# Start-up of the first batch rescheduled: its residual moved to GpSimd, modulation matmuls interleaved in separate column tiles, and the Vector and Tensor orders rearranged around keys, sums and queries

A Trainium2 kernel in raw Bass, reviewed for correctness before it was run.

## The reference

~~~python
import numpy as np
import jax
import jax.numpy as jnp
def _softmax(x, axis=-1):
    return jax.nn.softmax(x, axis=axis)
def _gelu(x):
    return jax.nn.gelu(x, approximate=True)
def _silu(x):
    return jax.nn.silu(x)
def _sigmoid(x):
    return jax.nn.sigmoid(x)
def _layernorm(x, axis=-1, eps=1e-05):
    m = jnp.mean(x, axis=axis, keepdims=True)
    v = jnp.var(x, axis=axis, keepdims=True)
    return (x - m) / jnp.sqrt(v + eps)
def _scatter_add(tgt, idx, src, axis=0):
    return tgt.at[idx].add(src)
def _segment_sum(src, seg, n):
    return jax.ops.segment_sum(src, seg, n)
kernel_name = 'mk_adaln_d1_jaxref_r4_9c84b6'
def setup_inputs(seed: int=0):
    np.random.seed(seed)
    _w = jnp.asarray
    def _L0_attn_setup():
        import jax, jax.numpy as jnp
        import numpy as np
        ROPE_THETA = 10000.0
        def rope(t, rot_dim):
            S = t.shape[-2]
            half = rot_dim // 2
            inv_freq = 1.0 / ROPE_THETA ** (jnp.arange(0, rot_dim, 2, dtype=jnp.float32) / rot_dim)
            freqs = jnp.arange(S, dtype=jnp.float32)[:, None] * inv_freq[None, :]
            freqs = jnp.repeat(freqs, 2, axis=-1)
            cos, sin = (jnp.cos(freqs), jnp.sin(freqs))
            t_rot, t_pass = (t[..., :rot_dim], t[..., rot_dim:])
            x = t_rot.reshape(*t_rot.shape[:-1], half, 2)
            rh = jnp.stack([-x[..., 1], x[..., 0]], axis=-1).reshape(t_rot.shape)
            t_rot = t_rot * cos + rh * sin
            return jnp.concatenate([t_rot, t_pass], axis=-1)
        def feature_map(x):
            norm = jnp.sqrt(jnp.sum(x * x, axis=-1, keepdims=True))
            return x / jnp.maximum(norm, 1e-12)
        key = jax.random.key(seed)
        kx, kwi, kwo = jax.random.split(key, 3)
        B, S, D = (8, 1024, 512)
        scale = 0.02
        return {'X': jax.random.normal(kx, (B, S, D), dtype=jnp.float32), 'W_in': jax.random.normal(kwi, (3 * D, D), dtype=jnp.float32) * scale, 'b_in': jnp.zeros((3 * D,), dtype=jnp.float32), 'W_out': jax.random.normal(kwo, (D, D), dtype=jnp.float32) * scale, 'b_out': jnp.zeros((D,), dtype=jnp.float32)}
    _L0_attn_in = _L0_attn_setup()
    def _L0_ffn_setup():
        import jax, jax.numpy as jnp
        import numpy as np
        H = 512
        E = 64
        I = 128
        SI = 128
        TOP_K = 8
        B, T = (2, 128)
        key = jax.random.key(seed)
        ks = jax.random.split(key, 8)
        s = 0.02
        return {'h': jax.random.normal(ks[0], (B, T, H), jnp.float32), 'gate_w': jax.random.normal(ks[1], (E, H), jnp.float32) * s, 'gu_w': jax.random.normal(ks[2], (E, 2 * I, H), jnp.float32) * s, 'dp_w': jax.random.normal(ks[3], (E, H, I), jnp.float32) * s, 'sh_gate_w': jax.random.normal(ks[4], (SI, H), jnp.float32) * s, 'sh_up_w': jax.random.normal(ks[5], (SI, H), jnp.float32) * s, 'sh_down_w': jax.random.normal(ks[6], (H, SI), jnp.float32) * s, 'sh_gate1_w': jax.random.normal(ks[7], (1, H), jnp.float32) * s}
    _L0_ffn_in = _L0_ffn_setup()
    _L0_c = _w((lambda *s: np.random.randn(*s).astype(np.float32) * 0.05)(4, 512))
    _L0_wmod = _w((lambda *s: np.random.randn(*s).astype(np.float32) * 0.05)(512, 6 * 512) * 512 ** (-0.5))
    _d = {'L0_attn_X': _L0_attn_in['X'], 'L0_attn_W_in': _L0_attn_in['W_in'], 'L0_attn_b_in': _L0_attn_in['b_in'], 'L0_attn_W_out': _L0_attn_in['W_out'], 'L0_attn_b_out': _L0_attn_in['b_out'], 'L0_ffn_gate_w': _L0_ffn_in['gate_w'], 'L0_ffn_gu_w': _L0_ffn_in['gu_w'], 'L0_ffn_dp_w': _L0_ffn_in['dp_w'], 'L0_ffn_sh_gate_w': _L0_ffn_in['sh_gate_w'], 'L0_ffn_sh_up_w': _L0_ffn_in['sh_up_w'], 'L0_ffn_sh_down_w': _L0_ffn_in['sh_down_w'], 'L0_ffn_sh_gate1_w': _L0_ffn_in['sh_gate1_w'], 'L0_c': _L0_c, 'L0_wmod': _L0_wmod}
    _x0 = _d['L0_attn_X']
    _d['L0_attn_X'] = jax.random.normal(jax.random.fold_in(jax.random.key(seed), 1), (4, 512, 512), dtype=_x0.dtype)
    del _x0
    return _d
def reference(L0_attn_X, L0_attn_W_in, L0_attn_b_in, L0_attn_W_out, L0_attn_b_out, L0_ffn_gate_w, L0_ffn_gu_w, L0_ffn_dp_w, L0_ffn_sh_gate_w, L0_ffn_sh_up_w, L0_ffn_sh_down_w, L0_ffn_sh_gate1_w, L0_c, L0_wmod):
    def _L0_attn_ref(X, W_in, b_in, W_out, b_out):
        import jax, jax.numpy as jnp
        import numpy as np
        ROPE_THETA = 10000.0
        def rope(t, rot_dim):
            S = t.shape[-2]
            half = rot_dim // 2
            inv_freq = 1.0 / ROPE_THETA ** (jnp.arange(0, rot_dim, 2, dtype=jnp.float32) / rot_dim)
            freqs = jnp.arange(S, dtype=jnp.float32)[:, None] * inv_freq[None, :]
            freqs = jnp.repeat(freqs, 2, axis=-1)
            cos, sin = (jnp.cos(freqs), jnp.sin(freqs))
            t_rot, t_pass = (t[..., :rot_dim], t[..., rot_dim:])
            x = t_rot.reshape(*t_rot.shape[:-1], half, 2)
            rh = jnp.stack([-x[..., 1], x[..., 0]], axis=-1).reshape(t_rot.shape)
            t_rot = t_rot * cos + rh * sin
            return jnp.concatenate([t_rot, t_pass], axis=-1)
        def feature_map(x):
            norm = jnp.sqrt(jnp.sum(x * x, axis=-1, keepdims=True))
            return x / jnp.maximum(norm, 1e-12)
        D = X.shape[-1]
        QKV = jnp.einsum('bsd,ed->bse', X, W_in) + b_in
        Q, K, V = jnp.split(QKV, 3, axis=-1)
        rot_dim = D // 2
        Q = rope(Q, rot_dim)
        K = rope(K, rot_dim)
        A = jnp.sum(feature_map(K) * V, axis=-2)
        Y = A[:, None, :] * Q
        Y = jnp.einsum('bsd,ed->bse', Y, W_out) + b_out
        return Y + X
    def _L0_ffn_ref(h, gate_w, gu_w, dp_w, sh_gate_w, sh_up_w, sh_down_w, sh_gate1_w):
        import jax, jax.numpy as jnp
        import numpy as np
        H = 512
        E = 64
        I = 128
        SI = 128
        TOP_K = 8
        B, T = (2, 128)
        Bb, Tt, Hh = h.shape
        x = h.reshape(Bb * Tt, Hh)
        N = x.shape[0]
        logits = x @ gate_w.T
        topv, topi = jax.lax.top_k(logits, TOP_K)
        rw = jax.nn.softmax(topv.astype(jnp.float32), axis=-1).astype(x.dtype)
        W = jnp.zeros((N, E), x.dtype).at[jnp.arange(N)[:, None], topi].set(rw)
        gu = jnp.einsum('nh,eih->nei', x, gu_w)
        gate, up = (gu[..., :I], gu[..., I:])
        inter = jax.nn.silu(gate) * up
        inter_w = inter * W[:, :, None]
        out = jnp.einsum('nei,ehi->nh', inter_w, dp_w)
        sh_inter = jax.nn.silu(x @ sh_gate_w.T) * (x @ sh_up_w.T)
        sh_out = sh_inter @ sh_down_w.T
        sh_g = jax.nn.sigmoid(x @ sh_gate1_w.T)
        out = out + sh_g * sh_out
        return out.reshape(Bb, Tt, Hh)
    x = L0_attn_X
    mod = (_silu(L0_c) @ L0_wmod).reshape(L0_c.shape[0], 6, 1, -1)
    sa, ca, ga, sb, cb, gb = (mod[:, 0], mod[:, 1], mod[:, 2], mod[:, 3], mod[:, 4], mod[:, 5])
    ga = (2 * (ga >= 0) - 1) * jnp.maximum(jnp.abs(ga), 0.25)
    gb = (2 * (gb >= 0) - 1) * jnp.maximum(jnp.abs(gb), 0.25)
    h = _layernorm(x, axis=-1) * (1 + ca) + sa
    x = x + ga * _L0_attn_ref(h, L0_attn_W_in, L0_attn_b_in, L0_attn_W_out, L0_attn_b_out)
    h = _layernorm(x, axis=-1) * (1 + cb) + sb
    x = x + gb * _L0_ffn_ref(h, L0_ffn_gate_w, L0_ffn_gu_w, L0_ffn_dp_w, L0_ffn_sh_gate_w, L0_ffn_sh_up_w, L0_ffn_sh_down_w, L0_ffn_sh_gate1_w)
    return x
_drawn_inputs = setup_inputs
def setup_inputs(seed=0):
    import zlib
    import numpy as np
    out = dict(_drawn_inputs(seed))
    spreads = {'L0_attn_b_in': (0.0, 0.312), 'L0_attn_b_out': (0.0, 0.35)}
    factors = {'L0_ffn_gate_w': 8.0,
     'L0_ffn_gu_w': 8.0,
     'L0_ffn_dp_w': 8.0,
     'L0_ffn_sh_gate_w': 8.0,
     'L0_ffn_sh_up_w': 8.0,
     'L0_ffn_sh_down_w': 8.0,
     'L0_ffn_sh_gate1_w': 8.0}
    for name, (base, spread) in spreads.items():
        noise = np.random.default_rng([zlib.crc32(name.encode()), seed]).standard_normal(out[name].shape)
        drawn = base * np.exp(spread * noise) if base else spread * noise
        out[name] = jnp.asarray(drawn.astype(out[name].dtype))
    for name, factor in factors.items():
        out[name] = (out[name] * factor).astype(out[name].dtype)
    return out
~~~

## The kernel before

This version passed the check below.

Parts that the change does not touch are left out, as marked.

~~~python
from contextlib import ExitStack
import numpy as np
import concourse.bass as bass
from concourse import mybir
ALU = mybir.AluOpType
ACT = mybir.ActivationFunctionType
F32 = mybir.dt.float32
BF16 = mybir.dt.bfloat16
I32 = mybir.dt.int32
U32 = mybir.dt.uint32
P = 128
BATCH = 4
SEQ = 512
D = 512
KC = D // P
TPB = SEQ // P
TOKENS = BATCH * SEQ
TILES = TOKENS // P
ROT = D // 2
HALF = ROT // 2
EXPERTS = 64
TOPK = 8
INNER = 128
EV = EXPERTS + 1
GU = 2 * INNER
WROW = KC * GU + D
WSLOTS = 4
SLOT_COLS = TOKENS // P
PAIRS = TOKENS * TOPK
XW = D + EXPERTS
EXPERT_TILES = TOKENS * TOPK // P + EXPERTS
PLAN = EXPERT_TILES + 8
ROUND = 8
AHEAD = 7
YBUFS = 4
ROUNDS = EXPERT_TILES // ROUND
assert AHEAD <= ROUND == PLAN - EXPERT_TILES
DUMMY_COL = EV * SLOT_COLS
BACK = 5
SOON = 2
FIRST_SUMS = 2 * BACK
EARLY = 2
LATE = TOPK - EARLY
BY_PE = 4
NMOD = 6
LN_EPS = 1e-5
NEG = -3.0e38
ROOT_GUESS = 1.8348545e-20
C_ID, C_TRI, C_TRI65, C_FLAT = 0, 128, 256, 256 + EV
CONSTS = C_FLAT + PLAN
PICKS = [(7, 6, 5), (4, 3), (2, 1), (0,)]
PARTS = [(1, 4), (4, 6), (6, 8), (8, 27), (27, 46), (46, EXPERTS + 1)]
PART_OF_TILE = [0, 0, 0, 1, 1, 2, 2, 5]
class Tally:
    def __init__(self, sem, start=0):
        self.sem, self.start, self.n = sem, start, 0
    def mark(self, ins):
        ins.then_inc(self.sem, 1)
        self.n += 1
        return self.start + self.n
def build(nc, x_in, w_in, b_col, b_row, w_out, b_out, gates, experts, c_t, w_mod, tables, rope_rows,
          rope_cols, out):
    slots = nc.dram_tensor("slot_table", [P * EXPERTS * SLOT_COLS, 1], I32)
    h2_rows = nc.dram_tensor("h2_rows", [TOKENS, XW], F32)
    y_rows = nc.dram_tensor("y_rows", [PAIRS, D], F32)
    h2t_kept = nc.dram_tensor("h2t_kept", [P, KC * SEQ], F32)
    mod_rows = nc.dram_tensor("mod_rows", [BATCH, NMOD * D], F32)
    ctx = ExitStack()
    with ctx:
        def sb(name, shape, dt=F32):
            return ctx.enter_context(nc.sbuf_tensor(name, shape, dt))
        def sem(name):
            return ctx.enter_context(nc.semaphore(name))
# ... lines 74 to 173 left out
        back_at = [((0, 1, 2), (9, 10, 11)), ((3, 4, 5), (12, 13, 14)), ((6, 7, 8), (23, 24, 25)),
                   ((16, 17, 18), (26, 27, 28)), ((20, 21, 22), (29, 30, 31))]
        back_half = [[(wqkv if h[0] >= 20 else front)[:, (h[0] % 20) * D:(h[0] % 20 + LATE // 2) * D]
                      .rearrange("p (k d) -> p k d", k=LATE // 2) for h in halves] for halves in back_at]
        back = [[half[:, k, :] for half in halves for k in range(LATE // 2)] for halves in back_half]
        early = ([wo[:, i, :] for i in range(4)] + [xn[:, i, :] for i in range(4)] + [h2[:, i, :] for i in range(4)]
                 + [rows_a[:, i, :] for i in range(3)] + [rows_b[:, i, :] for i in range(2)] + [bias_kv[:, i, :] for i in range(2)]
                 + [r[:, 2 * i:2 * i + 2, :].rearrange("p a c -> p (a c)") for r in (kcos, ksin) for i in range(2)]
                 + [qcos[:, :], qsin[:, :], shared_act[:, :], shared_inter[:, :]]
                 + [shared_w[:, i * D:(i + 1) * D] for i in range(3)] + [region[5][:, i * D:(i + 1) * D] for i in (2, 3)])
        early = [early[k * TILES:(k + 1) * TILES] for k in range(EARLY)]
        assert all(len(e) == TILES for e in early)
        modr = [h2[0:BATCH, 0:3, :], h2T[0:BATCH, 0:3, :]]
        bout_r = h2[0:BATCH, 3, :]
        first = [h2T[0:BATCH, 3, :], shared_inter[0:BATCH, :]]
        mod_t = [shared_w[0:BATCH, i * D:(i + 1) * D] for i in range(3)]
        bank = [ctx.enter_context(nc.psum_tensor(f"bank{i}", [P, 512], F32)) for i in range(8)]
        sum_bank = [bank[i] for i in (0, 1, 2, 3, 6)]
        QUAD = P // TPB
        mod_bank = [bank[m][0:BATCH, :] for m in (0, 1, 4)] + [bank[6][q * QUAD:q * QUAD + BATCH, :] for q in (2, 1, 0)]
        s_const = sem("s_const")
        s_cT = sem("s_cT")
        s_small = sem("s_small")
        s_wmod_part = [sem(f"s_wmod0_{k}") for k in range(KC)]
        s_wmod = [sem(f"s_wmod{i}") for i in range(NMOD)]
        s_x0 = sem("s_x0")
        s_x1 = sem("s_x1")
        s_xrest = sem("s_xrest")
        s_win = [sem("s_win_q"), sem("s_win_k"), sem("s_win_v")]
        s_att = sem("s_att")
        s_late = sem("s_late")
        s_modw = sem("s_modw")
        s_rows_a = sem("s_rows_a")
        s_rows_b = sem("s_rows_b")
        s_rows_g = sem("s_rows_g")
# ... lines 209 to 216 left out
        s_silu = sem("s_silu")
        s_mod = sem("s_mod")
        s_mod_late = sem("s_mod_late")
        s_modv = sem("s_modv")
# ... lines 221 to 224 left out
        s_v = sem("s_v")
        s_vl = sem("s_vl")
        s_va = sem("s_va")
        s_vb = sem("s_vb")
        s_vq = sem("s_vq")
        s_vc = sem("s_vc")
        s_vd = sem("s_vd")
        s_mv = sem("s_mv")
        s_xn = sem("s_xn")
        s_pres = sem("s_pres")
        s_res = sem("s_res")
        s_tpA = sem("s_tpA")
        s_hT = sem("s_hT")
        s_kv = sem("s_kv")
        s_kvr = sem("s_kvr")
        s_kro = sem("s_kro")
        s_ksq = sem("s_ksq")
        s_kvp = sem("s_kvp")
        s_rn = sem("s_rn")
        s_q = sem("s_q")
# ... lines 245 to 313 left out
        y_view = y_rows[:, :].rearrange("(g p k) d -> g p k d", p=P, k=TOPK)
        def x_at(g):
            return x[:, bass.ds(g * D, D)]
        def mod_row(m, b):
# ... lines 318 to 320 left out
        FIRST_TURN = (3, 5, 6, 7)
        LAST = BATCH - 1
        KEPT, HELD = 1, 2
# ... lines 324 to 328 left out
        HT = TPB // 2
        def finish_h2(eng, b, tiles=range(TPB)):
            eng.wait_ge(s_rows_b, 32 * (b + 1))
            eng.wait_ge(s_tpC, KC * (b + 1))
# ... lines 333 to 340 left out
        def _(sp):
            sp.dma_start(cT[:, :], c_t).then_inc(s_cT, 16)
            def load_wmod(m):
                sp.dma_start(wmod[m], w_mod[:, :, m * D:(m + 1) * D]).then_inc(s_wmod[m], 16)
            sp.dma_start(x_tiles[:, 0:TPB, :], x_view[0]).then_inc(s_x0, 16)
            for k in range(KC):
# ... lines 347 to 362 left out
            def load_rows_a(b):
                for m in range(3):
                    sp.dma_start(rows_a[:, m, :], mod_row(m, b)).then_inc(s_rows_a, 16)
            def load_rows_b(b):
                for m in range(2):
# ... lines 368 to 374 left out
            load_rows_a(0)
            sp.dma_start(x_tiles[:, TPB:2 * TPB, :], x_view[1]).then_inc(s_x1, 16)
            for m in range(3, NMOD):
                load_wmod(m)
# ... lines 379 to 387 left out
            def next_rows_a(b):
                sp.wait_ge(s_woa, KC * b)
                sp.wait_ge(s_res, TPB * b)
                load_rows_a(b)
            next_rows_a(1)
# ... lines 393 to 443 left out
            def all_landed(e):
                tiles = sp.value_load(cum_i[0:1, e:e + 1], min_val=e, max_val=EXPERT_TILES)
                for j, landed in enumerate(s_sc):
                    sp.wait_ge(landed, ((tiles + (YBUFS - 1 - j)) >> (YBUFS.bit_length() - 1)) * 16)
                    apart(sp)
            def read_early(k, groups):
# ... lines 450 to 493 left out
        def _(pool):
# ... lines 495 to 501 left out
            def scatter(b, first, last):
                pool.wait_ge(s_place, b + 1)
                for n in range(first, last):
                    put_pair(b, n // TOPK, n % TOPK, s_scat[b % 2])
            def scatter_picks(i, tiles):
                for k in PICKS[i]:
                    for n in tiles:
                        put_pair(LAST, n, k, s_scat_last[i])
            def landed(b, n):
                pool.wait_ge(s_scat[b % 2], 16 * (TOPK * TPB * (b // 2) + n))
            pool.wait_ge(s_prefill, 16)
            pool.wait_ge(s_fill, 3)
            for b in range(BATCH - 1):
                for n in range(0, TOPK * TPB, TOPK):
                    scatter(b, n, n + TOPK)
                    landed(b, n + TOPK)
            pool.wait_ge(s_place, LAST + 1)
            scatter_picks(0, range(HT))
            pool.wait_ge(s_place, LAST + 2)
            scatter_picks(0, range(HT, TPB))
            scatter_picks(1, range(TPB))
            def gather(t, s):
                if not (isinstance(t, int) and t < ROUND):
                    pool.wait_ge(s_T, t - ROUND + 1)
                    pool.wait_ge(s_wgt, t - ROUND + 1)
# ... lines 527 to 543 left out
            pool.wait_ge(s_shg, KEPT + 1)
            def first_gathers(tiles):
                for n in tiles:
                    pool.wait_ge(s_gid, n + 1)
# ... lines 548 to 573 left out
        def _(sc):
            sc.wait_ge(s_cT, 16)
            sc.activation(silu_c[:, :], cT[:, :], ACT.Silu).then_inc(s_silu, 1)
            def norm1(b):
                sc.wait_ge(s_mv, b + 1)
                if b:
                    sc.wait_ge(s_tpA, KC * b)
                    sc.wait_ge(s_res, TPB * b)
                for i in range(TPB):
                    sc.activation(xn[:, i, :], x_at(b * TPB + i), ACT.Identity, bias=shift[:, b * TPB + i:b * TPB + i + 1],
                                  scale=rstd[:, b * TPB + i:b * TPB + i + 1]).then_inc(s_xn, 1)
            def turned_h(b, part=range(KC)):
                sc.wait_ge(s_modv, 1)
                if b:
                    sc.wait_ge(s_q, KC * b)
                for c in part:
                    sc.wait_ge(s_tpA, KC * b + c + 1)
                    at = c * BATCH + b
                    sc.activation(hT[:, c, :], bank[c % 2 if b else FIRST_TURN[c]][:, :], ACT.Identity, bias=firstc[:, at:at + 1],
                                  scale=firstc[:, KC * BATCH + at:KC * BATCH + at + 1]).then_inc(s_hT, 1)
            def key_norms(b, tiles=range(TPB)):
                for i in tiles:
                    sc.wait_ge(s_kro, TPB * b + i + 1)
# ... lines 597 to 638 left out
            def turned_h2_half(b, j):
                sc.wait_ge(s_res, TPB * BATCH)
                for c in range(KC):
                    sc.wait_ge(s_tpC, KC * b + 2 * j + c // 2 + 1)
# ... lines 643 to 656 left out
            def shared_silu(b):
                sc.wait_ge(s_shg, b + 1)
                if b == KEPT:
                    sc.wait_ge(s_shi, 1)
                sc.wait_ge(s_ksq, TPB * (2 if b == 0 else BATCH))
                sc.activation(act_of[b], bank[gate_banks[b]][:, :], ACT.Silu).then_inc(s_shs, 1)
            norm1(0)
# ... lines 664 to 735 left out
        def _(ve):
            def step(t, ins):
                ve.wait_ge(t.sem, t.mark(ins))
            t0 = Tally(s_v)
            ve.memset(ones_bf[:, :], 1.0).then_inc(s_cst, 1)
            ve.memset(ones1[:, :], 1.0).then_inc(s_cst, 1)
            step(t0, ve.memset(heads[:, :], 0.0))
            for i in range(TPB):
                ve.memset(heads[i * QUAD:i * QUAD + 1, :], 1.0).then_inc(s_cst, 1)
            ve.memset(mask[:, :, 0:1], 1.0).then_inc(s_cst, 1)
            ve.memset(seen[:, TPB, :], 0.0).then_inc(s_cst, 1)
            def one_over_root(t, n, to, last, cols=slice(0, TPB)):
                step(t, ve.tensor_scalar(to.bitcast(I32), var[:, n, cols].bitcast(I32), 1, 0x7fffffff,
                                         ALU.logical_shift_right, ALU.bitwise_xor))
                step(t, ve.tensor_scalar(to, to, ROOT_GUESS, None, ALU.mult))
                for i in range(3):
                    step(t, ve.scalar_tensor_tensor(out=corr[:, n, cols], in0=to, scalar=-0.5, in1=to, op0=ALU.mult, op1=ALU.mult))
                    step(t, ve.tensor_tensor(corr[:, n, cols], corr[:, n, cols], var[:, n, cols], ALU.mult))
                    done = ve.scalar_tensor_tensor(out=to, in0=corr[:, n, cols], scalar=1.5, in1=to, op0=ALU.add, op1=ALU.mult)
                    if last is None or i < 2:
                        step(t, done)
                    else:
                        done.then_inc(last, 1)
            def stats1(b):
                t = Tally(s_vl, (2 * TPB + 13) * b)
                at = slice(b * TPB, (b + 1) * TPB)
                if b:
                    ve.wait_ge(s_mv, b)
                for i in range(TPB):
                    a = t.mark(ve.bn_stats(stats[:, i, :], x_at(b * TPB + i)))
                for i in range(TPB):
                    ve.wait_ge(s_vl, a - TPB + 1 + i)
                    apart(ve)
                    c = t.mark(ve.bn_aggr(mean_var[:, b * TPB + i, :], stats[:, i, :]))
                ve.wait_ge(s_vl, c)
                step(t, ve.tensor_scalar(var[:, 0, :], mean_var[:, at, 1], LN_EPS, None, ALU.add))
                one_over_root(t, 0, rstd[:, at], None)
                step(t, ve.tensor_tensor(std[:, at], var[:, 0, :], rstd[:, at], ALU.mult))
                ve.scalar_tensor_tensor(out=shift[:, at], in0=mean_var[:, at, 0], scalar=-1.0, in1=rstd[:, at],
                                        op0=ALU.mult, op1=ALU.mult).then_inc(s_mv, 1)
            def residual(b, tiles=range(TPB)):
                for i in tiles:
                    g = b * TPB + i
                    ve.wait_ge(s_rows_a, 48 * (b + 1))
                    ve.wait_ge(s_xn, g + 1)
                    if g:
                        ve.wait_ge(s_res, g)
                    ve.scalar_tensor_tensor(out=res_t, in0=rows_a[:, 1, :], scalar=std[:, g:g + 1], in1=xn[:, i, :],
                                            op0=ALU.add, op1=ALU.mult).then_inc(s_pres, 1)
                    ve.wait_ge(s_pres, g + 1)
                    ve.scalar_tensor_tensor(out=x_at(g), in0=res_t, scalar=mean_var[:, g, 0:1], in1=rows_a[:, 2, :],
                                            op0=ALU.add, op1=ALU.add).then_inc(s_res, 1)
            ve.wait_ge(s_x0, 16)
            stats1(0)
            ve.wait_ge(s_const, 16)
            ve.tensor_copy(tri_bf[:, :], const[:, C_TRI:C_TRI + P]).then_inc(s_cst, 1)
            ve.wait_ge(s_mod, 2)
            t0.mark(ve.tensor_copy(first[0], mod_bank[0]))
            step(t0, ve.tensor_scalar(first[1], mod_bank[1], 1.0, None, ALU.add))
            ve.nop().then_inc(s_first, 1)
            ve.wait_ge(s_modT, 1)
            ve.tensor_copy(firstc[:, :], bank[2][:, 0:2 * KC * BATCH]).then_inc(s_modv, 1)
            def away_from_zero(m, to):
                g = mod_bank[m]
                if m >= 3:
                    ve.wait_ge(s_mod_late, 3)
                else:
                    ve.wait_ge(s_mod, m + 1)
                t0.mark(ve.tensor_scalar(mod_t[0], g, 0.0, 2.0, ALU.is_ge, ALU.mult))
                step(t0, ve.tensor_scalar(mod_t[2], g, -1.0, 0.25, ALU.mult, ALU.max))
                step(t0, ve.tensor_tensor(mod_t[1], g, mod_t[2], ALU.max))
                step(t0, ve.tensor_scalar(mod_t[2], mod_t[0], -1.0, None, ALU.add))
                step(t0, ve.tensor_tensor(to, mod_t[2], mod_t[1], ALU.mult))
            away_from_zero(2, modr[0][:, 0, :])
            ve.wait_ge(s_small, 32)
            step(t0, ve.tensor_tensor(mod_t[0], bout_r, first[0], ALU.add))
            t0.mark(ve.tensor_tensor(modr[0][:, 1, :], modr[0][:, 0, :], first[1], ALU.mult))
            step(t0, ve.tensor_tensor(modr[0][:, 2, :], modr[0][:, 0, :], mod_t[0], ALU.mult))
            ve.nop().then_inc(s_modr, 1)
            VA = TPB * 6 + 11
            VQ = 4 + 1
            def keys_values(b, tiles=range(TPB)):
                for i in tiles:
                    t = Tally(s_va, VA * b + 6 * i)
                    ve.wait_ge(s_kv, 2 * TPB * b + 2 * i + 1)
                    if i or b:
                        ve.wait_ge(s_ksq, TPB * b + i)
                        ve.wait_ge(s_kvp, TPB * b + i)
                    t.mark(ve.tensor_tensor(kb, bank[2][:, :], bias_kv[:, 0, :], ALU.add))
                    ve.wait_ge(s_va, t.start + t.n)
                    ve.nop().then_inc(s_kvr, 1)
                    t.mark(ve.tensor_tensor(rope_t[:, 0:HALF], kb[:, HALF:ROT], ksin[:, i, 0:HALF], ALU.mult))
                    c = t.mark(ve.tensor_tensor(rope_t[:, HALF:ROT], kb[:, 0:HALF], ksin[:, i, HALF:ROT], ALU.mult))
                    ve.wait_ge(s_va, c)
                    step(t, ve.tensor_tensor(kb[:, 0:ROT], kb[:, 0:ROT], kcos[:, i, :], ALU.mult))
                    step(t, ve.tensor_tensor(kb[:, 0:ROT], kb[:, 0:ROT], rope_t[:, 0:ROT], ALU.add))
                    ve.nop().then_inc(s_kro, 1)
                    ve.wait_ge(s_kv, 2 * TPB * b + 2 * i + 2)
                    step(t, ve.tensor_tensor(vb, bank[3][:, :], bias_kv[:, 1, :], ALU.add))
                    ve.nop().then_inc(s_kvr, 1)
                    if i == 0 and b:
                        ve.wait_ge(s_as, b)
                    ve.tensor_tensor(kv[:, i, :], kb, vb, ALU.mult).then_inc(s_kvp, 1)
            def key_roots(b):
                t = Tally(s_va, VA * b + 6 * TPB)
                ve.wait_ge(s_ksq, TPB * (b + 1))
                step(t, ve.tensor_scalar(var[:, 2, :], ksq[:, :], 1e-24, None, ALU.max))
# ... lines 843 to 847 left out
            def rope_queries(b):
                t = Tally(s_vq, VQ * b)
                ve.wait_ge(s_qT, KC * b + 2)
                if b:
                    ve.wait_ge(s_qro, 2 * b)
                t.mark(ve.tensor_tensor(rope_q[0], qT[:, 1, :], qsin[:, :], ALU.mult))
                c = t.mark(ve.tensor_tensor(rope_q[1], qT[:, 0, :], qsin[:, :], ALU.mult))
                ve.wait_ge(s_vq, c)
                t.mark(ve.tensor_tensor(qT[:, 0, :], qT[:, 0, :], qcos[:, :], ALU.mult))
                c = t.mark(ve.tensor_tensor(qT[:, 1, :], qT[:, 1, :], qcos[:, :], ALU.mult))
                ve.wait_ge(s_vq, c)
                ve.tensor_tensor(qT[:, 0, :], qT[:, 0, :], rope_q[0], ALU.subtract).then_inc(s_qro, 1)
                ve.tensor_tensor(qT[:, 1, :], qT[:, 1, :], rope_q[1], ALU.add).then_inc(s_qro, 1)
                assert t.n == VQ - 1, t.n
            def take_sums(b):
                ve.wait_ge(s_ar, TPB * (b + 1))
                if b:
                    ve.wait_ge(s_as, b)
                ve.tensor_copy(arow[:, :], bank[7][:, :]).then_inc(s_arow, 1)
            def weigh_w_out(b):
                t = Tally(s_vq, VQ * b + VQ - 1)
                ve.wait_ge(s_as, b + 1)
                ve.wait_ge(s_rows_a, 48 * (b + 1))
                if b:
                    ve.wait_ge(s_woa, KC * b)
# ... lines 873 to 875 left out
                for k in range(KC):
                    ve.scalar_tensor_tensor(out=woa[:, k, :], in0=wo[:, k, :], scalar=asum[:, k:k + 1],
                                            in1=rows_a[:, 0, :], op0=ALU.mult, op1=ALU.mult).then_inc(s_woa, 1)
            VD = 5 + TPB
            def spots(b, at, t):
# ... lines 881 to 916 left out
            VB = 3 * TPB + 12
            def add_x(b, i, t=None):
# ... lines 919 to 923 left out
                ve.wait_ge(s_o, TPB * b + i + 1)
                ve.wait_ge(s_res, TPB * b + i + 1)
                step(t, ve.tensor_tensor(g, bank[4 + i % 2][:, :], g, ALU.add))
                ve.nop().then_inc(s_or, 1)
# ... lines 928 to 983 left out
            VC = 3 + 3 * TPB
            def choose(b):
# ... lines 986 to 998 left out
                for i in range(TPB):
                    t.mark(ve.match_replace(replaced[:, i, :], topv[:, i, :], logit[:, i, 1:EV], NEG))
                ve.wait_ge(s_vc, t.start + t.n)
                step(t, ve.tensor_tensor(mask[:, :, 1:EV], replaced[:, :, :], logit[:, :, 1:EV], ALU.not_equal))
# ... lines 1003 to 1011 left out
            def scale_down(b):
                ve.wait_ge(s_rows_g, 16 * BATCH)
                ve.wait_ge(s_shw, 16)
                ve.tensor_tensor(down_w[b], shared_w[:, KC * GU:WROW], rows_g[:, b, :], ALU.mult).then_inc(s_dw, 1)
            def shared_sum(b, tiles=range(TPB)):
                for i in tiles:
                    g = b * TPB + i
                    ve.wait_ge(s_shd, g + 1)
                    ve.scalar_tensor_tensor(out=x_at(g), in0=bank[down_banks[b][i]][:, :], scalar=gate_sh[:, g:g + 1],
                                            in1=x_at(g), op0=ALU.mult, op1=ALU.add).then_inc(s_sht, 1)
            def tokens(t, n):
                col = ve.value_load(plan[0:1, 0, bass.ds(t, 1)], min_val=0, max_val=DUMMY_COL)
                if not (isinstance(t, int) and t < ROUND):
                    ve.wait_ge(s_T, t - ROUND + 1)
                ve.tensor_scalar(gid[:, n:n + 1], tbl[:, bass.ds(col, 1)], TOPK.bit_length() - 1, None,
                                 ALU.logical_shift_right).then_inc(s_gid, 1)
            def first_tokens(tiles):
                for n in tiles:
                    ve.wait_ge(s_tbl[PART_OF_TILE[n]], 16)
                    tokens(n, n)
            ve.wait_ge(s_att, 16 * 3)
            keys_values(0)
            key_roots(0)
            residual(0)
            ve.wait_ge(s_x1, 16)
            stats1(1)
            away_from_zero(5, modr[1][:, 2, :])
            ve.wait_ge(s_mod_late, 3)
            t0.mark(ve.tensor_scalar(modr[1][:, 0, :], mod_bank[4], 1.0, None, ALU.add))
            step(t0, ve.tensor_copy(modr[1][:, 1, :], mod_bank[3]))
            ve.nop().then_inc(s_modr, 1)
            ve.wait_ge(s_late, 16 * 4)
            rope_queries(0)
            take_sums(0)
            ve.wait_ge(s_modT, 2)
            ve.tensor_copy(secondc[:, :], bank[0][:, 0:2 * KC * BATCH]).then_inc(s_modv, 1)
            weigh_w_out(0)
            ve.wait_ge(s_xrest, 16 * (BATCH - 2))
            for b in range(BATCH):
                if b + 1 < BATCH:
                    for i in range(TPB):
                        add_x(b, i)
                        if b == 1:
                            shared_sum(0, range(i, i + 1))
                        if i + 1 < TPB:
                            residual(b + 1, range(i, i + 1))
                    roots2(b)
                    keys_values(b + 1, range(0, 2))
                    residual(b + 1, range(TPB - 1, TPB))
                    if b + 2 < BATCH:
                        stats1(b + 2)
                    choose(b)
                    keys_values(b + 1, range(2, 3))
                    places(b)
                    keys_values(b + 1, range(3, 4))
                    key_roots(b + 1)
                    weights(b)
                    rope_queries(b + 1)
                    take_sums(b + 1)
                    finish_h2(ve, b, range(0, HT))
                    weigh_w_out(b + 1)
                    finish_h2(ve, b, range(HT, TPB))
                    if b == 0:
                        shared_inner(0)
                        scale_down(0)
                else:
                    tb, tc, td = Tally(s_vb, VB * b), Tally(s_vc, VC * b), Tally(s_vd, VD * b)
                    scale_down(1)
                    add_x(b, 0, tb)
# ... lines 1081 to 1143 left out
            LISTS = [(), (5,), (6,), (7, 8), (9, 10), (11, 12), (13,), (14,)]
# ... lines 1145 to 1172 left out
            take_y(used * ROUND - 1, used - 1, ROUND - 1)
            tf = Tally(s_fm)
            def late_pair(g, into):
                part = back[g % BACK]
# ... lines 1177 to 1188 left out
            for g in range(TILES):
                if g < FIRST_SUMS:
                    ve.wait_ge(s_esum, g + 1)
                else:
                    ve.wait_ge(s_pool_sum, g - FIRST_SUMS + 1)
                if g >= BACK:
                    late_pair(g, early[0])
                    ve.wait_ge(s_pre, g + 1)
                ve.wait_ge(s_ft, g + 1)
                step(tf, ve.tensor_tensor(early[0][g], early[0][g], sum_bank[g % BACK][:, :], ALU.add))
                step(tf, ve.tensor_tensor(early[0][g], early[0][g], rows_g[:, g // TPB, :], ALU.mult))
                ve.tensor_tensor(x_at(g), x_at(g), early[0][g], ALU.add).then_inc(s_fo, 1)
        @block.tensor
        def _(pe):
            pe.wait_ge(s_silu, 1)
            def modulate(m):
                if m:
                    pe.wait_ge(s_wmod[m], 16)
                for k in range(KC):
                    if m == 0:
                        pe.wait_ge(s_wmod_part[k], 16)
                    mm = pe.matmul(mod_bank[m], silu_c[:, k * BATCH:(k + 1) * BATCH], wmod[m][:, k, :],
                                   start=(k == 0), stop=(k == KC - 1))
                mm.then_inc(s_mod, 1)
            def modulate_side_by_side(ms):
                for m in ms:
                    pe.wait_ge(s_wmod[m], 16)
                for k in range(KC):
                    for m in ms:
                        q = (NMOD - 1 - m) * QUAD
                        mm = pe.matmul(mod_bank[m], silu_c[:, k * BATCH:(k + 1) * BATCH], wmod[m][:, k, :],
                                       start=(k == 0), stop=(k == KC - 1), tile_position=(0, q))
                        if k == KC - 1:
                            mm.then_inc(s_mod_late, 1)
            modulate(0)
            modulate(1)
            pe.wait_ge(s_const, 16)
            for c in range(KC):
                for i in range(TPB):
                    if c == 0:
                        pe.wait_ge(s_xn, i + 1)
                    mm = pe.transpose(bank[FIRST_TURN[c]][:, i * P:(i + 1) * P], xn[:, i, c * P:(c + 1) * P], ident)
                mm.then_inc(s_tpA, 1)
            pe.wait_ge(s_first, 1)
            for m in range(2):
                for c in range(KC):
                    at = (m * KC + c) * BATCH
                    mm = pe.transpose(bank[2][:, at:at + BATCH], first[m][:, c * P:(c + 1) * P], ident[0:BATCH, 0:BATCH])
            mm.then_inc(s_modT, 1)
            modulate(2)
            def turn_h(b, part=range(KC)):
                for c in part:
                    if c < 2 and b >= 2:
                        pe.wait_ge(s_h2T, KC * (b - 1))
                    if c < 2 and b:
                        pe.wait_ge(s_hT, KC * b)
                    if c >= 2:
                        pe.wait_ge(s_hT, KC * b + c - 1)
                    for i in range(TPB):
                        if c == 0:
                            pe.wait_ge(s_xn, TPB * b + i + 1)
                        mm = pe.transpose(bank[c % 2][:, i * P:(i + 1) * P], xn[:, i, c * P:(c + 1) * P], ident)
                    mm.then_inc(s_tpA, 1)
            def keys_values(b, *groups):
                pe.wait_ge(s_hT, KC * (b + 1))
                if b >= 2:
                    pe.wait_ge(s_sht, TPB)
                for i, j in groups or [(i, j) for i in range(TPB) for j in range(2)]:
                    if i or b:
                        pe.wait_ge(s_kvr, 2 * TPB * b + 2 * (i - 1) + j + 1)
                    for k in range(KC):
                        mm = pe.matmul(bank[2 + j][:, :], hT[:, k, i * P:(i + 1) * P],
                                       win[:, k, (j + 1) * D:(j + 2) * D], start=(k == 0), stop=(k == KC - 1))
                    mm.then_inc(s_kv, 1)
            def queries(b, part=range(KC)):
                for c in part:
                    if c < 2 and b:
                        pe.wait_ge(s_or, TPB * b)
                    if c >= 2:
                        pe.wait_ge(s_qT, KC * b + c - 1)
                    for k in range(KC):
                        mm = pe.matmul(bank[4 + c % 2][:, :], win[:, k, c * P:(c + 1) * P], hT[:, k, :],
                                       start=(k == 0), stop=(k == KC - 1))
                    mm.then_inc(s_q, 1)
            def sum_keys(b):
                pe.wait_ge(s_rn, b + 1)
                pe.wait_ge(s_kvp, TPB * (b + 1))
                if b:
                    pe.wait_ge(s_top, b)
                for i in range(TPB):
                    at = slice(i * QUAD, (i + 1) * QUAD)
                    mm = pe.matmul(bank[7][at, :], krn[:, i:i + 1].to_broadcast([P, QUAD]), kv[:, i, :], start=True, stop=True,
                                   tile_position=(0, i * QUAD))
                    mm.then_inc(s_ar, 1)
            def turn_sums(b):
                pe.wait_ge(s_arow, b + 1)
                pe.wait_ge(s_cst, 2 + TPB)
# ... lines 1286 to 1303 left out
            def turn_h2(b, part=range(KC)):
                pe.wait_ge(s_xn2, TPB * (b + 1))
                pe.wait_ge(s_hT, KC * min(b + 2, BATCH))
                if b:
                    pe.wait_ge(s_h2T, KC * b)
# ... lines 1309 to 1324 left out
            def turn_h2_half(b, j):
                pe.wait_ge(s_xn2, TPB * b + HT * (j + 1))
                pe.wait_ge(s_hT, KC * BATCH)
                pe.wait_ge(s_h2T, KC * b + KC * j)
                for c in range(KC):
# ... lines 1330 to 1343 left out
            def shared_gate_up(b, halves=range(2)):
# ... lines 1345 to 1349 left out
                if b == HELD:
                    pe.wait_ge(s_or, TPB * BATCH)
                pe.wait_ge(s_kvr, 2 * TPB * (2 if b == 0 else BATCH))
                if b == KEPT:
                    pe.wait_ge(s_sht, TPB)
# ... lines 1355 to 1359 left out
                if j == 1:
                    mm.then_inc(s_shg, 1)
            def shared_down(b, tiles=range(TPB)):
                pe.wait_ge(s_shi, b + 1)
                pe.wait_ge(s_dw, b + 1)
                for i in tiles:
                    if b == 0 and i >= 2:
                        pe.wait_ge(s_sht, i - 1)
                    if b == KEPT and i == 2:
                        pe.wait_ge(s_plan, 2)
                    if b == HELD and i >= 2:
                        pe.wait_ge(s_sht, TPB * KEPT + i - 1)
                    if b == LAST and i >= 2:
                        pe.wait_ge(s_sht, TPB * HELD + i - 1)
                    if b == LAST and i < 2:
                        pe.wait_ge(s_sht, TPB * KEPT + i + 3)
                    pe.matmul(bank[down_banks[b][i]][:, :], inter_of[b][:, i * P:(i + 1) * P], down_w[b],
                              start=True, stop=True).then_inc(s_shd, 1)
            def rank(b, tiles=range(TPB)):
                pe.wait_ge(s_woa, KC * (b + 1))
                if b:
                    pe.wait_ge(s_rd, b)
                for i in tiles:
                    pe.wait_ge(s_mask, TPB * b + i + 1)
                    o = bank[6][:, 8 + i * EV:8 + (i + 1) * EV]
                    pe.matmul(o, tri_bf[:, :], mask[:, i, :], start=True, stop=False)
                    pe.matmul(o, ones_bf[:, :], seen[:, i, :], start=False, stop=True).then_inc(s_rk, 1)
            pe.wait_ge(s_win[1], 16)
            keys_values(0, (0, 0))
            pe.wait_ge(s_win[2], 16)
            keys_values(0, *[(i, j) for i in range(TPB) for j in range(2)][1:])
            modulate_side_by_side(range(3, NMOD))
            pe.wait_ge(s_modr, 1)
            pe.wait_ge(s_win[0], 16)
            queries(0, range(0, 3))
            pe.wait_ge(s_modr, 2)
            sum_keys(0)
            queries(0, range(3, KC))
            for m in range(2):
                for c in range(KC):
                    at = (m * KC + c) * BATCH
                    mm = pe.transpose(bank[0][:, at:at + BATCH], modr[1][:, m, c * P:(c + 1) * P], ident[0:BATCH, 0:BATCH])
            mm.then_inc(s_modT, 1)
            turn_sums(0)
            pe.wait_ge(s_modv, 2)
            turn_h(1, range(0, 2))
            pe.wait_ge(s_late, 16 * 4)
            pe.wait_ge(s_cst, 5 + TPB)
            for b in range(BATCH):
                for i in range(TPB):
                    project(b, i)
                    if i == 0 and b + 1 < BATCH:
                        turn_h(b + 1, range(2, KC))
                    if b == 1:
                        shared_down(0, range(i, i + 1))
                if b == LAST:
# ... lines 1416 to 1420 left out
                    rank(b, range(HT, TPB))
                else:
                    keys_values(b + 1, (0, 0), (0, 1), (1, 0))
                    turn_h2(b, range(0, 2))
                    keys_values(b + 1, (1, 1))
                    turn_h2(b, range(2, KC))
                    keys_values(b + 1, (2, 0))
                    score(b)
                    keys_values(b + 1, (2, 1), (3, 0))
                    rank(b)
                    keys_values(b + 1, (3, 1))
                    queries(b + 1, range(0, 2))
                    sum_keys(b + 1)
                    queries(b + 1, range(2, 3))
                    turn_sums(b + 1)
                    queries(b + 1, range(3, KC))
                    if b == 0:
# ... lines 1438 to 1573 left out
def kernel(**inputs):
# ... lines 1575 to 1578 left out
    for name, a in _layout(inputs).items():
        arrays[f"in_{name}"] = a
        args.append(nc.dram_tensor(f"in_{name}", a.shape, mybir.dt.from_np(a.dtype), kind="ExternalInput").ap())
    out = nc.dram_tensor("out_dram", (TOKENS, D), F32, kind="ExternalOutput").ap()
# ... lines 1583 to 1586 left out
~~~

## The change

The change shortens the path to the first attention block. Batch 0's residual leaves the Vector engine for GpSimd, using the identity std·xn + mean = x, so three plain tensor ops suffice. The second and third modulation products run interleaved in different column tiles, and the first key matmuls start as each chunk of `hT` arrives. Batch 1's statistics fill gaps between key and value work, and the key sums and weighted `W_out` for batch 0 are produced before the queries are rotated.

~~~diff
--- before.py
+++ after.py
@@ -189,9 +189,9 @@
         mod_t = [shared_w[0:BATCH, i * D:(i + 1) * D] for i in range(3)]
         bank = [ctx.enter_context(nc.psum_tensor(f"bank{i}", [P, 512], F32)) for i in range(8)]
         sum_bank = [bank[i] for i in (0, 1, 2, 3, 6)]
         QUAD = P // TPB
-        mod_bank = [bank[m][0:BATCH, :] for m in (0, 1, 4)] + [bank[6][q * QUAD:q * QUAD + BATCH, :] for q in (2, 1, 0)]
+        mod_bank = [bank[0][0:BATCH, :], bank[1][QUAD:QUAD + BATCH, :], bank[4][0:BATCH, :]] + [bank[6][q * QUAD:q * QUAD + BATCH, :] for q in (2, 1, 0)]
         s_const = sem("s_const")
         s_cT = sem("s_cT")
         s_small = sem("s_small")
         s_wmod_part = [sem(f"s_wmod0_{k}") for k in range(KC)]
@@ -231,8 +231,9 @@
         s_vd = sem("s_vd")
         s_mv = sem("s_mv")
         s_xn = sem("s_xn")
         s_pres = sem("s_pres")
+        s_first_res = sem("s_first_res")
         s_res = sem("s_res")
         s_tpA = sem("s_tpA")
         s_hT = sem("s_hT")
         s_kv = sem("s_kv")
@@ -508,8 +509,17 @@
                     for n in tiles:
                         put_pair(LAST, n, k, s_scat_last[i])
             def landed(b, n):
                 pool.wait_ge(s_scat[b % 2], 16 * (TOPK * TPB * (b // 2) + n))
+            pool.wait_ge(s_rows_a, 48)
+            for i in range(TPB):
+                pool.wait_ge(s_xn, i + 1)
+                if i:
+                    pool.wait_ge(s_res, i)
+                pool.tensor_tensor(res_t, rows_a[:, 1, :], xn[:, i, :], ALU.mult).then_inc(s_first_res, 1)
+                pool.tensor_tensor(x_at(i), x_at(i), rows_a[:, 2, :], ALU.add).then_inc(s_first_res, 1)
+                pool.wait_ge(s_first_res, 2 * i + 2)
+                pool.tensor_tensor(x_at(i), x_at(i), res_t, ALU.add).then_inc(s_res, 1)
             pool.wait_ge(s_prefill, 16)
             pool.wait_ge(s_fill, 3)
             for b in range(BATCH - 1):
                 for n in range(0, TOPK * TPB, TOPK):
@@ -755,15 +765,18 @@
                     if last is None or i < 2:
                         step(t, done)
                     else:
                         done.then_inc(last, 1)
-            def stats1(b):
-                t = Tally(s_vl, (2 * TPB + 13) * b)
+            def stats1_of(b, t, tiles):
+                if b:
+                    ve.wait_ge(s_mv, b)
+                for i in tiles:
+                    t.mark(ve.bn_stats(stats[:, i, :], x_at(b * TPB + i)))
+            def stats1(b, t=None, tiles=range(TPB)):
+                t = t or Tally(s_vl, (2 * TPB + 13) * b)
                 at = slice(b * TPB, (b + 1) * TPB)
-                if b:
-                    ve.wait_ge(s_mv, b)
-                for i in range(TPB):
-                    a = t.mark(ve.bn_stats(stats[:, i, :], x_at(b * TPB + i)))
+                stats1_of(b, t, tiles)
+                a = t.start + t.n
                 for i in range(TPB):
                     ve.wait_ge(s_vl, a - TPB + 1 + i)
                     apart(ve)
                     c = t.mark(ve.bn_aggr(mean_var[:, b * TPB + i, :], stats[:, i, :]))
@@ -781,9 +794,9 @@
                     if g:
                         ve.wait_ge(s_res, g)
                     ve.scalar_tensor_tensor(out=res_t, in0=rows_a[:, 1, :], scalar=std[:, g:g + 1], in1=xn[:, i, :],
                                             op0=ALU.add, op1=ALU.mult).then_inc(s_pres, 1)
-                    ve.wait_ge(s_pres, g + 1)
+                    ve.wait_ge(s_pres, g - TPB + 1)
                     ve.scalar_tensor_tensor(out=x_at(g), in0=res_t, scalar=mean_var[:, g, 0:1], in1=rows_a[:, 2, :],
                                             op0=ALU.add, op1=ALU.add).then_inc(s_res, 1)
             ve.wait_ge(s_x0, 16)
             stats1(0)
@@ -813,9 +826,9 @@
             step(t0, ve.tensor_tensor(modr[0][:, 2, :], modr[0][:, 0, :], mod_t[0], ALU.mult))
             ve.nop().then_inc(s_modr, 1)
             VA = TPB * 6 + 11
             VQ = 4 + 1
-            def keys_values(b, tiles=range(TPB)):
+            def keys_values(b, tiles=range(TPB), between=None):
                 for i in tiles:
                     t = Tally(s_va, VA * b + 6 * i)
                     ve.wait_ge(s_kv, 2 * TPB * b + 2 * i + 1)
                     if i or b:
@@ -829,8 +842,10 @@
                     ve.wait_ge(s_va, c)
                     step(t, ve.tensor_tensor(kb[:, 0:ROT], kb[:, 0:ROT], kcos[:, i, :], ALU.mult))
                     step(t, ve.tensor_tensor(kb[:, 0:ROT], kb[:, 0:ROT], rope_t[:, 0:ROT], ALU.add))
                     ve.nop().then_inc(s_kro, 1)
+                    if between:
+                        between(i)
                     ve.wait_ge(s_kv, 2 * TPB * b + 2 * i + 2)
                     step(t, ve.tensor_tensor(vb, bank[3][:, :], bias_kv[:, 1, :], ALU.add))
                     ve.nop().then_inc(s_kvr, 1)
                     if i == 0 and b:
@@ -1029,24 +1044,27 @@
                 for n in tiles:
                     ve.wait_ge(s_tbl[PART_OF_TILE[n]], 16)
                     tokens(n, n)
             ve.wait_ge(s_att, 16 * 3)
-            keys_values(0)
+            t1 = Tally(s_vl, 2 * TPB + 13)
+            def first_stats(i):
+                if i >= 2:
+                    ve.wait_ge(s_x1, 16)
+                    stats1_of(1, t1, [i - 2])
+            keys_values(0, between=first_stats)
             key_roots(0)
-            residual(0)
-            ve.wait_ge(s_x1, 16)
-            stats1(1)
             away_from_zero(5, modr[1][:, 2, :])
             ve.wait_ge(s_mod_late, 3)
             t0.mark(ve.tensor_scalar(modr[1][:, 0, :], mod_bank[4], 1.0, None, ALU.add))
             step(t0, ve.tensor_copy(modr[1][:, 1, :], mod_bank[3]))
             ve.nop().then_inc(s_modr, 1)
+            take_sums(0)
+            stats1(1, t1, range(2, TPB))
             ve.wait_ge(s_late, 16 * 4)
+            weigh_w_out(0)
             rope_queries(0)
-            take_sums(0)
             ve.wait_ge(s_modT, 2)
             ve.tensor_copy(secondc[:, :], bank[0][:, 0:2 * KC * BATCH]).then_inc(s_modv, 1)
-            weigh_w_out(0)
             ve.wait_ge(s_xrest, 16 * (BATCH - 2))
             for b in range(BATCH):
                 if b + 1 < BATCH:
                     for i in range(TPB):
@@ -1200,17 +1218,18 @@
                 ve.tensor_tensor(x_at(g), x_at(g), early[0][g], ALU.add).then_inc(s_fo, 1)
         @block.tensor
         def _(pe):
             pe.wait_ge(s_silu, 1)
-            def modulate(m):
-                if m:
-                    pe.wait_ge(s_wmod[m], 16)
-                for k in range(KC):
+            def modulate(m, chunks=range(KC)):
+                for k in chunks:
                     if m == 0:
                         pe.wait_ge(s_wmod_part[k], 16)
+                    elif k == 0:
+                        pe.wait_ge(s_wmod[m], 16)
                     mm = pe.matmul(mod_bank[m], silu_c[:, k * BATCH:(k + 1) * BATCH], wmod[m][:, k, :],
-                                   start=(k == 0), stop=(k == KC - 1))
-                mm.then_inc(s_mod, 1)
+                                   start=(k == 0), stop=(k == KC - 1), tile_position=(0, QUAD if m == 1 else 0))
+                if k == KC - 1:
+                    mm.then_inc(s_mod, 1)
             def modulate_side_by_side(ms):
                 for m in ms:
                     pe.wait_ge(s_wmod[m], 16)
                 for k in range(KC):
@@ -1220,9 +1239,12 @@
                                        start=(k == 0), stop=(k == KC - 1), tile_position=(0, q))
                         if k == KC - 1:
                             mm.then_inc(s_mod_late, 1)
             modulate(0)
-            modulate(1)
+            modulate(1, range(0, 2))
+            for k in range(2):
+                modulate(2, [k])
+                modulate(1, [2 + k])
             pe.wait_ge(s_const, 16)
             for c in range(KC):
                 for i in range(TPB):
                     if c == 0:
@@ -1234,9 +1256,9 @@
                 for c in range(KC):
                     at = (m * KC + c) * BATCH
                     mm = pe.transpose(bank[2][:, at:at + BATCH], first[m][:, c * P:(c + 1) * P], ident[0:BATCH, 0:BATCH])
             mm.then_inc(s_modT, 1)
-            modulate(2)
+            modulate(2, range(2, KC))
             def turn_h(b, part=range(KC)):
                 for c in part:
                     if c < 2 and b >= 2:
                         pe.wait_ge(s_h2T, KC * (b - 1))
@@ -1249,15 +1271,18 @@
                             pe.wait_ge(s_xn, TPB * b + i + 1)
                         mm = pe.transpose(bank[c % 2][:, i * P:(i + 1) * P], xn[:, i, c * P:(c + 1) * P], ident)
                     mm.then_inc(s_tpA, 1)
             def keys_values(b, *groups):
-                pe.wait_ge(s_hT, KC * (b + 1))
+                if b:
+                    pe.wait_ge(s_hT, KC * (b + 1))
                 if b >= 2:
                     pe.wait_ge(s_sht, TPB)
                 for i, j in groups or [(i, j) for i in range(TPB) for j in range(2)]:
                     if i or b:
                         pe.wait_ge(s_kvr, 2 * TPB * b + 2 * (i - 1) + j + 1)
                     for k in range(KC):
+                        if b == 0 and i == 0:
+                            pe.wait_ge(s_hT, k + 1)
                         mm = pe.matmul(bank[2 + j][:, :], hT[:, k, i * P:(i + 1) * P],
                                        win[:, k, (j + 1) * D:(j + 2) * D], start=(k == 0), stop=(k == KC - 1))
                     mm.then_inc(s_kv, 1)
             def queries(b, part=range(KC)):
@@ -1390,18 +1415,19 @@
             keys_values(0, *[(i, j) for i in range(TPB) for j in range(2)][1:])
             modulate_side_by_side(range(3, NMOD))
             pe.wait_ge(s_modr, 1)
             pe.wait_ge(s_win[0], 16)
-            queries(0, range(0, 3))
+            queries(0, range(0, 1))
+            sum_keys(0)
+            queries(0, range(1, 2))
+            turn_sums(0)
+            queries(0, range(2, KC))
             pe.wait_ge(s_modr, 2)
-            sum_keys(0)
-            queries(0, range(3, KC))
             for m in range(2):
                 for c in range(KC):
                     at = (m * KC + c) * BATCH
                     mm = pe.transpose(bank[0][:, at:at + BATCH], modr[1][:, m, c * P:(c + 1) * P], ident[0:BATCH, 0:BATCH])
             mm.then_inc(s_modT, 1)
-            turn_sums(0)
             pe.wait_ge(s_modv, 2)
             turn_h(1, range(0, 2))
             pe.wait_ge(s_late, 16 * 4)
             pe.wait_ge(s_cst, 5 + TPB)
~~~

## The check

The check is the build for the chip, then a run in the instruction-level simulator with its race detector on. The run must end, and the outputs must be finite and agree with the reference within bounds. The ways it can end:

A. it passes
B. a data race: two accesses to the same memory (SBUF, PSUM or DRAM) that nothing orders, a PSUM bank conflict among them
C. a semaphore race: a wait that different increments can meet, or an increment or clear that is not ordered with a wait and can change what the wait sees
D. deadlock or hang: instructions wait on each other for ever, whether the build finds the cycle, the simulator stops, or the run times out
E. NaN or inf turns up in an output or on the way
F. wrong values: finite, but they differ from the reference by more than the check allows
G. a read of memory that was never written or still holds another tile's data, or an access out of bounds
H. the build refuses the kernel: no space, an operand or instruction that the hardware rules do not allow, or a check of the builder such as low-precision accumulation
I. the chip stops the program with an error

## The review, before the run

**GpSimd residual, batch 0.**
- The old form gives (r1+std)·xn + mean + r2, which equals r1·xn + x + r2. The new ops compute the same value.
- `rows_a` is ordered by `pool.wait_ge(s_rows_a, 48)`, which is three loads of 16.
- `x_at(i)` is overwritten only after `s_xn >= i+1`, when ScalarE has read it. The batch 0 `bn_stats` lie behind `s_mv`, ahead of that.
- `res_t` is rewritten only after `s_res >= i`. The third op waits for `s_first_res >= 2i+2`, which needs all increments so far.
- `next_rows_a(1)` and `norm1(1)` wait for `s_res >= 4`, which covers GpSimd's reads.
- Vector's first residual is now g=4. It waits for `s_res >= 4`, then for `s_pres >= g-TPB+1 = 1`. Both counts fit.
- The storage behind `res_t` is not shown. The waits in the visible code suggest it is separate from `kb` and `rope_t`.

**Modulation.**
- `mod_bank[1]` at partitions 32–35 of bank 1 matches `tile_position=(0, QUAD)`.
- `s_mod` still rises in the order 0, 1, 2, because only k=3 increments it. Bank 4's group stays open across transposes that use banks 3, 5, 6, 7 and 2, so nothing clears it.

**Early keys on the Tensor engine.**
- Bank 2 is written once `s_hT >= 1`. ScalarE waits for `s_modv` before that increment, so `firstc` has already been copied out.
- Bank 3 is written after the (0,0) group has waited for `s_hT >= 4`.

**Split statistics.**
- `stats1(0)` uses 4+4+1+11+1 = 21 marks, so `t1` correctly starts at 21.
- Two marks come early and two later, so a=25 and the waits are 22 to 25. `s_x1` guards the loads.

**Tensor engine order.**
- Moving `s_modr >= 2` behind `turn_sums(0)` is safe. `turn_sums` waits for `s_arow`, and Vector issues `take_sums(0)` only after its waited reads of `mod_bank[3..5]`.
- `queries(0, range(0, 1))` and `sum_keys(0)` need nothing that Vector produces later.

**Vector order and the `s_vq` tally.** This deserves the least trust. `rope_queries` and `weigh_w_out` share one semaphore with hard-coded bases.
- `rope_queries(b)` uses `Tally(s_vq, VQ * b)` and asserts `t.n == VQ - 1`, so it accounts for counts 1 to 4 when b=0.
- `weigh_w_out(b)` uses `Tally(s_vq, VQ * b + VQ - 1)`. Its base for b=0 is 4, and `VQ = 4 + 1` leaves it exactly one mark.

The change places `weigh_w_out(0)` before `rope_queries(0)`, and neither base is adjusted. The diff's line offsets show no edit inside either function.

The lines holding the mark are left out. They sit just before the loop that uses `asum[:, k:k + 1]` as a scalar, so the op is almost certainly the one that fills `asum`. A same-engine read of a fresh [P,1] scalar operand needs a semaphore wait or an explicit drain. The Trainium skill, "VectorE: DVE Perf Modes", says such a read was measured stale with no semaphore between the two consecutive ops. The usual `step(t, ...)` would therefore wait for `s_vq >= 5`.

At that point `s_vq` has been incremented once. Its other four increments come from `rope_queries(0)`, which is later in Vector's own in-order stream. Vector waits on itself for ever. The Tensor engine then stalls at `pe.wait_ge(s_modv, 2)`, and the rest follows.

Were that wait absent, `rope_queries(0)` would still be wrong. Its `wait_ge(s_vq, 2)` and `wait_ge(s_vq, 4)` would each be met one increment early, leaving `qT` reads and overwrites unordered.

The loop for b ≥ 1 keeps rope before weigh, so only the first batch is affected. No earlier fault was found before Vector reaches this wait.

Chances: A 5%, B 5%, C 2%, D 84%, E 1%, F 1%, G 1%, H 1%, I 0%.

Forecast: D

## The result

The version deadlocked.

~~~text
DeadlockException: Deadlock detected!
simulate(): machine quiescent with 24 timeline(s) still parked — deadlock:
  core 0 I-1437: parked on SemWait { wait: SyncWait { sync_type: semaphore, id: 162, ant_name: Some("s_tpA"), wait_mode: sem_ge_imm, wait_value: Some(5), wait_reg: None }, receive_overhead_ns: 8 }
  core 0 I-1439: parked on DeviceAcquire { device: Engine { engine: Activation, component: WAIT_STAGE }, role: OTHER, parts: DeviceParts { mask: 65535, mode: 0 } }
  core 0 I-1441: parked on DeviceAcquire { device: Engine { engine: Activation, component: WAIT_STAGE }, role: OTHER, parts: DeviceParts { mask: 65535, mode: 0 } }
  core 0 I-1443: parked on DeviceAcquire { device: Engine { engine: Activation, component: WAIT_STAGE }, role: OTHER, parts: DeviceParts { mask: 65535, mode: 0 } }
  core 0 I-1445: parked on DeviceAcquire { device: Engine { engine: Activation, component: WAIT_STAGE }, role: OTHER, parts: DeviceParts { mask: 65535, mode: 0 } }
  core 0 I-1446: parked on DeviceAcquire { device: Engine { engine: Activation, component: WAIT_STAGE }, role: OTHER, parts: DeviceParts { mask: 65535, mode: 0 } }
  core 0 I-1447: parked on DeviceAcquire { device: Engine { engine: Activation, component: WAIT_STAGE }, role: OTHER, parts: DeviceParts { mask: 65535, mode: 0 } }
  core 0 I-1448: parked on DeviceAcquire { device: Engine { engine: Activation, component: WAIT_STAGE }, role: OTHER, parts: DeviceParts { mask: 65535, mode: 0 } }
  core 0 I-1451: parked on DeviceAcquire { device: Engine { engine: Activation, component: WAIT_STAGE }, role: OTHER, parts: DeviceParts { mask: 65535, mode: 0 } }
  core 0 I-2569: parked on SemWait { wait: SyncWait { sync_type: semaphore, id: 154, ant_name: Some("s_vq"), wait_mode: sem_ge_imm, wait_value: Some(5), wait_reg: None }, receive_overhead_ns: 7 }
  core 0 I-2570: parked on DeviceAcquire { device: Engine { engine: DVE, component: WAIT_STAGE }, role: OTHER, parts: DeviceParts { mask: 65535, mode: 0 } }
  core 0 I-2571: parked on DeviceAcquire { device: Engine { engine: DVE, component: WAIT_STAGE }, role: OTHER, parts: DeviceParts { mask: 65535, mode: 0 } }
  core 0 I-2572: parked on DeviceAcquire { device: Engine { engine: DVE, component: WAIT_STAGE }, role: OTHER, parts: DeviceParts { mask: 65535, mode: 0 } }
  core 0 I-2574: parked on DeviceAcquire { device: Engine { engine: DVE, component: WAIT_STAGE }, role: OTHER, parts: DeviceParts { mask: 65535, mode: 0 } }
  core 0 I-2575: parked on DeviceAcquire { device: Engine { engine: DVE, component: WAIT_STAGE }, role: OTHER, parts: DeviceParts { mask: 65535, mode: 0 } }
[cut]
~~~

## The repair

A later version passed the same check. Against the failing version:

~~~diff
--- before.py
+++ after.py
@@ -1054,20 +1054,20 @@
             key_roots(0)
             away_from_zero(5, modr[1][:, 2, :])
             ve.wait_ge(s_mod_late, 3)
             t0.mark(ve.tensor_scalar(modr[1][:, 0, :], mod_bank[4], 1.0, None, ALU.add))
             step(t0, ve.tensor_copy(modr[1][:, 1, :], mod_bank[3]))
             ve.nop().then_inc(s_modr, 1)
             take_sums(0)
             stats1(1, t1, range(2, TPB))
             ve.wait_ge(s_late, 16 * 4)
+            rope_queries(0)
             weigh_w_out(0)
-            rope_queries(0)
             ve.wait_ge(s_modT, 2)
             ve.tensor_copy(secondc[:, :], bank[0][:, 0:2 * KC * BATCH]).then_inc(s_modv, 1)
             ve.wait_ge(s_xrest, 16 * (BATCH - 2))
             for b in range(BATCH):
                 if b + 1 < BATCH:
                     for i in range(TPB):
                         add_x(b, i)
                         if b == 1:
                             shared_sum(0, range(i, i + 1))
~~~

## Why

**The lines.** In Vector's start-up code the change puts `weigh_w_out(0)` before `rope_queries(0)`. Both functions count on one semaphore, `s_vq`, from fixed bases, and the change does not touch those bases.

- `rope_queries(b)` opens with `t = Tally(s_vq, VQ * b)`. It makes four marks and asserts `t.n == VQ - 1`. For b=0 its marks stand for values 1 to 4.
- `weigh_w_out(b)` opens with `t = Tally(s_vq, VQ * b + VQ - 1)`. With `VQ = 4 + 1` its base for b=0 is 4, so its first mark stands for value 5.

`Tally.mark` adds one to the hardware semaphore but returns `self.start + self.n`. The base is an assumption about what has already run. It holds only while rope comes before weigh in Vector's stream.

**Waiter and holder.** In Vector's code order after the change, the waiter comes first. It is the wait for 5 inside `weigh_w_out(0)`. The holder comes next in the same stream: the four marks of `rope_queries(0)`. When the wait is reached, the tally bases account for one increment, weigh's own mark (in lines left out), and the other four lie behind the wait. Vector therefore waits for instructions that it can only reach after the wait.

**The message.** The tool shows a wait on `Some("s_vq")` with `wait_value: Some(5)`, and DVE instructions parked behind it on `WAIT_STAGE`. In the printed code only `weigh_w_out(0)` produces the value 5. `rope_queries(0)` waits for 2 and 4, and `rope_queries(1)` starts from base 5 and waits for 7 and 9.

The ScalarE entry follows from this. Its wait is `s_tpA` for 5, which is `KC * b + c + 1` with b=1 and c=0 in `turned_h`. The fifth increment comes from `turn_h(1, range(0, 2))` on the Tensor engine. That stands after `pe.wait_ge(s_modv, 2)`, and the second `s_modv` increment is the `secondc` copy, which Vector issues after both functions. The Tensor engine's own entry is not in the printed part of the log, so this middle link rests on the code.

**The repair.** The repair moves one line, so that `rope_queries(0)` stands directly before `weigh_w_out(0)`. The four rope marks then come first, weigh's mark makes the fifth, and the wait for 5 can be met. This cures the fault: the running count and the tally bases agree again, and no wait was dropped. The loop for later batches already had this order.

The rest of the change stays as it was: the GpSimd residual, the interleaved modulation, the split statistics, the early key matmuls and the Tensor order. The later version passed the same check with all of it, so none of it caused this failure. The early `take_sums(0)` also stays.

Another cure would keep weigh first and give batch 0 its own bases: 0 for weigh and 1 for rope. That was not run.

**Not settled.** The lines of `weigh_w_out` that make and wait on the mark are left out, so the wait's place there is inferred from its value and base. The tool does not print the value that `s_vq` held. The log is cut after fifteen of its 24 parked entries.

## On a chip

It would hang on a chip too, since a semaphore wait whose missing increments lie later in the same engine's stream can never be met. The Trainium skill, "PSUM — Partial Sum Buffer", says the VectorE queue is strict FIFO, so nothing behind the wait can overtake it. No run on a chip is shown.

## The review in hindsight

The review was right in letter and in cause. The deciding step was to write out both bases on `s_vq` for b=0. It set "Its base for b=0 is 4" against the new call order and saw that "neither base is adjusted".

It also had to bridge lines that are left out. It inferred a mark and a wait from `VQ = 4 + 1` leaving exactly one count, and from `asum[:, k:k + 1]` being read as a scalar soon after it is filled. The tool's `wait_value: Some(5)` confirms the predicted `s_vq >= 5`.

The review followed the stall as far as `pe.wait_ge(s_modv, 2)` and stopped at "the rest follows". One more step gives the ScalarE wait for `s_tpA` at 5, which is the first entry in the log. That is an omission, not an error.

Its findings that the GpSimd residual, the statistics tally and the modulation tiles are safe agree with the later version, which kept all three and passed.

## What to carry to other kernels

When a change reorders calls on one engine, list every semaphore those calls share and recompute each hard-coded base in the new order. A counter whose wait values are fixed at build time encodes the call order, and swapping two users can make an engine wait on its own later instructions. An assert on the number of marks inside one function does not catch this, because the count per function is unchanged. Check the one-off start-up sequence apart from the steady loop, since here only the former was reordered.
